# A change to a kernel

A Trainium2 kernel in Tile for eight cores. Each change is traced through the code before it is run; then its result is given, and at the end why.

## The inputs

From the reference program:

~~~python
kernel_name = 'mk_adaln_d1_jaxref_r8_816e53'
~~~

The reference program's inputs, by name, type and shape, before any split over the cores:

~~~text
L0_attn_x: bfloat16 [32, 256, 128]
L0_attn_W_q: bfloat16 [128, 1024]
L0_attn_W_k: bfloat16 [128, 1024]
L0_attn_W_v: bfloat16 [128, 1024]
L0_attn_W_gate: bfloat16 [128, 1024]
L0_attn_b_gate: bfloat16 [1024]
L0_attn_W_o: bfloat16 [1024, 128]
L0_ffn_shared_gate: bfloat16 [256, 128]
L0_ffn_shared_up: bfloat16 [256, 128]
L0_ffn_shared_down: bfloat16 [128, 256]
L0_ffn_gate_w: bfloat16 [8, 128, 256]
L0_ffn_up_w: bfloat16 [8, 128, 256]
L0_ffn_down_w: bfloat16 [8, 256, 128]
L0_ffn_router_w: bfloat16 [8, 128]
L0_ffn_routing_bias: bfloat16 [8]
L0_c: bfloat16 [32, 128]
L0_wmod: bfloat16 [128, 768]
~~~

## The kernel

This version passes the check below. Lines that stand in the diff are not repeated here, as marked.

~~~python
import contextlib
import concourse.bass as bass
from concourse import mybir
BF = mybir.dt.bfloat16
HF = mybir.dt.float16
F32 = mybir.dt.float32
F32R = mybir.dt.float32r
U32 = mybir.dt.uint32
ACT = mybir.ActivationFunctionType
OP = mybir.AluOpType
CORES = ("core_a", "core_b", "hbm")
def input_shard_spec():
    return {"L0_attn_x": (CORES, None, None), "L0_c": (CORES, None)}
def kernel(tc, ins, outs):
    nc = tc.nc
    out = outs[0]
    NB, T, D = 4, 256, 128
    NT = NB * 2
    NTOK = NB * T
    HP = 8
    NE = 9
    with contextlib.ExitStack() as ctx:
        const = ctx.enter_context(tc.sbuf_pool(name="const", bufs=1))
        work = ctx.enter_context(tc.sbuf_pool(name="work", bufs=2))
# ... lines 25 to 42 stand in the diff
        wo = load("wo", [128, HP, D], ins["L0_attn_W_o"].rearrange("(n p) d -> p n d", p=128), const)
        sg_n = load("sg_n", [128, 2, D], ins["L0_ffn_shared_gate"].rearrange("(n p) h -> p n h", p=128))
# ... lines 45 to 63 stand in the diff
        ident4 = const.tile([NB, NB], F32, name="ident4")
        tri(ident4[:], NB, OP.is_equal)
        ident = const.tile([128, 128], HF, name="ident")
        tri(ident[:], 128, OP.is_equal)
        mask = const.tile([128, 2, 128], HF, name="mask")
        tri(mask[:, 0, :], 128, OP.is_ge)
        tri(mask[:, 1, :], 128, OP.is_ge)
        tneg = const.tile([128, 128], HF, name="tneg")
        nc.gpsimd.tensor_scalar(out=tneg[:], in0=mask[:, 0, :], scalar1=1.0, scalar2=None, op0=OP.subtract)
        identb = const.tile([128, 128], BF, name="identb")
# ... lines 74 to 94 stand in the diff
        qt = const.tile([128, HP, NTOK], F32R, name="qt")
        kt = const.tile([128, HP, NTOK], F32R, name="kt")
        modT = const.tile([128, 6, NB], F32, name="modT")
        ca1 = const.tile([128, NB], F32, name="ca1")
        cb1 = const.tile([128, NB], F32, name="cb1")
# ... lines 100 to 112 stand in the diff
                                 start=True, stop=True)
# ... lines 114 to 145 stand in the diff
                    nc.tensor.matmul(pa[:, i, :], lhsT=L[:, i, ch], rhs=(tneg[:] if i % 2 == 0 else mask[:, 0, :]),
                                     start=True, stop=True)
                eq = early.tile([128, NTOK], F32, name="eq", bufs=2)
# ... lines 149 to 176 stand in the diff
                    nc.tensor.transpose(pw[:, n * 128:(n + 1) * 128], src[:, n, :], identb[:])
                nc.scalar.copy(dst[:, 8, :], pw[:, 0:256])
            pw = small.tile([128, 1024], BF, name="pw", tag="small")
            for n in range(2):
                nc.tensor.transpose(pw[:, n * 128:(n + 1) * 128], sd_n[:, n * 128:(n + 1) * 128], identb[:])
            nc.tensor.transpose(pw[:, 256:264], rw_n[:], identb[0:8, 0:8])
            nc.scalar.copy(dw[:, 8, :, :], pw[:, 0:256].rearrange("p (n h) -> p n h", n=2))
# ... lines 184 to 245 stand in the diff
            nc.vector.reciprocal(rl[:], lg[:])
            probs = work.tile([128, 2, 8], F32, name="probs")
            nc.vector.tensor_tensor(out=probs[:], in0=sl[:], in1=rl[:], op=OP.mult)
            top = work.tile([128, 2, 8], F32, name="top")
# ... lines 250 to 274 stand in the diff
                nc.scalar.copy(wt[:], pwt[:].rearrange("p i t -> p (i t)"))
                wd = dram.tile([8, 256], HF, name=f"wd{b}")
# ... lines 277 to 329 stand in the diff
~~~

## The check

Each version is built for the chip and then run in the instruction-level simulator with its race detector on. The run must end, and the outputs must be finite and agree with the reference within bounds. A version can fail by a data race, a semaphore race, a deadlock, NaN or inf, wrong values, a read of memory that it has not written, or a refusal by the build. The simulator fills memory that was never written with NaN and refuses most reads of bytes that still belong to an earlier tile. Tile gives a tile its slot at its first write; tiles of one tag take their slots in the order in which the code first writes them, while other ready work may be reordered; a deadlock over slots is found when the kernel is built. The race detector takes semaphore waits and drains, with what follows from them, as order. Queue order serves between TensorE's matmuls and transposes, except in the row-tile case below; on another engine it does not order a compute instruction's write after an earlier compute instruction's read, whatever the distance. It also counts as data races, when nothing orders them, two engines on one PSUM bank and 32-partition quadrant, reads included; two matmuls from different row tiles of one tiling mode into one bank and quadrant; and two Pool instructions in which different Q7 cores both read or both write the same 16 partitions, the cores being counted from each operand's start partition. A wait on an engine's compute instruction covers its earlier compute instructions. Most reads of SBUF or PSUM bytes last written under another tensor's name are refused, padding included.

## Change 1, to the kernel above

~~~diff
--- before.py
+++ after.py
@@ -25,18 +25,20 @@
         early_ctx = ctx.enter_context(contextlib.ExitStack())
         early = early_ctx.enter_context(tc.sbuf_pool(name="early", bufs=1))
         dram = ctx.enter_context(tc.tile_pool(name="dram", bufs=1, space=bass.MemoryType.DRAM))
+        c_sb = const.tile([NB, D], BF, name="c_sb")
+        nc.scalar.dma_start(out=c_sb[:], in_=ins["L0_c"][:, :])
         x_sb = const.tile([128, NB, 2, D], BF, name="x_sb")
         nc.sync.dma_start(out=x_sb[:], in_=ins["L0_attn_x"].rearrange("b (p n) d -> p b n d", n=2))
-        c_sb = const.tile([NB, D], BF, name="c_sb")
-        nc.scalar.dma_start(out=c_sb[:], in_=ins["L0_c"][:, :])
         wmod = early.tile([128, 768], BF, name="wmod")
         nc.scalar.dma_start(out=wmod[:], in_=ins["L0_wmod"][:, :])
         def load(name, shape, src, pool=early):
             t = pool.tile(shape, BF, name=name)
             nc.sync.dma_start(out=t[:], in_=src)
             return t
+        bgz = early.tile([128, 1024], BF, name="bgz")
+        nc.gpsimd.memset(bgz[:], 0.0)
         wg = load("wg", [128, 1024], ins["L0_attn_W_gate"][:, :])
-        bg = load("bg", [1, 1024], ins["L0_attn_b_gate"].rearrange("(o f) -> o f", o=1))
+        nc.sync.dma_start(out=bgz[0:1, :], in_=ins["L0_attn_b_gate"].rearrange("(o f) -> o f", o=1))
         wv = load("wv", [128, 1024], ins["L0_attn_W_v"][:, :])
         wq = load("wq", [128, 1024], ins["L0_attn_W_q"][:, :])
         wk = load("wk", [128, 1024], ins["L0_attn_W_k"][:, :])
@@ -45,19 +47,23 @@
         su_n = load("su_n", [128, 2, D], ins["L0_ffn_shared_up"].rearrange("(n p) h -> p n h", p=128))
         sd_n = load("sd_n", [128, 256], ins["L0_ffn_shared_down"][:, :])
         rw_n = load("rw_n", [8, D], ins["L0_ffn_router_w"][:, :])
-        rb = load("rb", [1, 8], ins["L0_ffn_routing_bias"].rearrange("(o f) -> o f", o=1), const)
+        rb = const.tile([128, 8], BF, name="rb")
+        nc.sync.dma_start(out=rb[:], in_=ins["L0_ffn_routing_bias"].rearrange("(o f) -> o f", o=1).to_broadcast([128, 8]))
         gw = const.tile([128, NE, 256], BF, name="gw")
         nc.sync.dma_start(out=gw[:, 0:8, :], in_=ins["L0_ffn_gate_w"].rearrange("e h i -> h e i"))
         uw = const.tile([128, NE, 256], BF, name="uw")
         nc.sync.dma_start(out=uw[:, 0:8, :], in_=ins["L0_ffn_up_w"].rearrange("e h i -> h e i"))
         dw = const.tile([128, NE, 2, D], BF, name="dw")
         nc.sync.dma_start(out=dw[:, 0:8, :, :], in_=ins["L0_ffn_down_w"].rearrange("e (n p) h -> p e n h", p=128))
-        ones_f = const.tile([128, 128], F32, name="ones_f")
+        ones_f = const.tile([128, 512], F32, name="ones_f")
         nc.vector.memset(ones_f[:], 1.0)
-        ones1 = const.tile([1, 128], HF, name="ones1")
-        nc.vector.memset(ones1[:], 1.0)
-        mhalf = const.tile([128, NT], F32, name="mhalf")
+        mhalf = const.tile([128, 4], F32, name="mhalf")
         nc.vector.memset(mhalf[:], -0.5)
+        warm = early.tile([128, 512], HF, name="warm")
+        nc.vector.memset(warm[:], 0.0)
+        row1 = const.tile([128, 128], HF, name="row1")
+        nc.vector.memset(row1[:], 0.0)
+        nc.vector.memset(row1[0:1, :], 1.0)
         def tri(t, n, op):
             nc.gpsimd.affine_select(out=t, in_=ones_f[0:n, 0:n], pattern=[[1, n]], compare_op=op, fill=0.0, base=0,
                                     channel_multiplier=-1)
@@ -74,21 +80,28 @@
         nc.gpsimd.tensor_copy(identb[:], ident[:])
         iota8 = const.tile([128, 8], F32, name="iota8")
         nc.gpsimd.iota(iota8[:], pattern=[[1, 8]], base=0, channel_multiplier=0, allow_small_or_imprecise_dtypes=True)
-        wmod32 = early.tile([128, 768], F32, name="wmod32")
-        nc.gpsimd.tensor_copy(wmod32[:, 0:256], wmod[:, 0:256])
-        nc.gpsimd.tensor_copy(wmod32[:, 256:768], wmod[:, 256:768])
-        def ln_stats(src, tag):
-            st = work.tile([128, 2, 6], F32, name="st" + tag)
-            mv = work.tile([128, 2, 2], F32, name="mv" + tag)
-            for i in range(2):
+        def ln(src, n, tag, act_slots):
+            st = work.tile([128, n, 6], F32, name="st" + tag)
+            mv = work.tile([128, n, 2], F32, name="mv" + tag)
+            for i in range(n):
                 nc.vector.bn_stats(out=st[:, i, :], in_=src(i))
-            for i in range(2):
+            for i in range(n):
                 nc.vector.bn_aggr(out=mv[:, i, :], in_=st[:, i, :])
-            var = work.tile([128, 2], F32, name="var" + tag)
+            rstd = work.tile([128, n], F32, name="rstd" + tag)
+            var = work.tile([128, n], F32, name="var" + tag)
             nc.vector.tensor_scalar(out=var[:], in0=mv[:, :, 1], scalar1=1e-5, scalar2=None, op0=OP.add)
-            rstd = work.tile([128, 2], F32, name="rstd" + tag)
-            nc.gpsimd.tensor_tensor(out=rstd[:], in0=var[:], in1=mhalf[:, 0:2], op=OP.pow)
-            return mv, rstd
+            nc.gpsimd.tensor_tensor(out=rstd[:], in0=var[:], in1=mhalf[:, 0:n], op=OP.pow)
+            xn = work.tile([128, n, D], HF, name="xn" + tag)
+            if act_slots:
+                nb = work.tile([128, n], F32, name="nb" + tag)
+                nc.vector.scalar_tensor_tensor(out=nb[:], in0=mv[:, :, 0], scalar=-1.0, in1=rstd[:], op0=OP.mult, op1=OP.mult)
+            for i in range(n):
+                if i in act_slots:
+                    nc.scalar.activation(xn[:, i, :], src(i), ACT.Identity, scale=rstd[:, i:i + 1], bias=nb[:, i:i + 1])
+                else:
+                    nc.vector.tensor_scalar(out=xn[:, i, :], in0=src(i), scalar1=mv[:, i, 0:1], scalar2=rstd[:, i:i + 1],
+                                            op0=OP.subtract, op1=OP.mult)
+            return xn
         hT = early.tile([128, NTOK], HF, name="hT")
         L = early.tile([128, NT, 1024], HF, name="L")
         v = const.tile([128, NT, 1024], HF, name="v")
@@ -100,13 +113,43 @@
         gab = const.tile([128, 2, NB, D], F32, name="gab")
         wog = const.tile([128, NB, HP, D], HF, name="wog")
         rwT = const.tile([128, 8], BF, name="rwT")
+        oTs = [const.tile([128, HP, 256], HF, name=f"oT{b}") for b in range(NB)]
+        def mask_all(sc):
+            nc.gpsimd.affine_select(out=sc, in_=sc, pattern=[[0, sc.shape[1]], [0, 2], [1, 128]], compare_op=OP.is_ge, fill=0.0,
+                                    base=0, channel_multiplier=-1)
+        def scores(b, hp, dst):
+            t0 = b * 256
+            for h in range(2):
+                r = slice(h * 64, h * 64 + 64)
+                o3 = dst(h).rearrange("p (a f) -> p a f", a=3)
+                nc.tensor.matmul(o3[:, 0:3:2, :], lhsT=kt[r, hp, t0:t0 + 128], rhs=qt[r, hp, t0:t0 + 256], start=True, stop=True)
+                nc.tensor.matmul(o3[:, 1, :], lhsT=kt[r, hp, t0 + 128:t0 + 256], rhs=qt[r, hp, t0 + 128:t0 + 256],
+                                 start=True, stop=True)
+        def attend(b, hp, sc, po):
+            for h in range(2):
+                c0 = hp * 128 + h * 64
+                s3 = sc[:, h, :].rearrange("p (a f) -> p a f", a=3)
+                nc.tensor.matmul(po[h * 64:h * 64 + 64, :], lhsT=v[:, 2 * b, c0:c0 + 64], rhs=s3[:, 0:3:2, :],
+                                 start=True, stop=False)
+                nc.tensor.matmul(po[h * 64:h * 64 + 64, 128:256], lhsT=v[:, 2 * b + 1, c0:c0 + 64], rhs=s3[:, 1, :],
+                                 start=False, stop=True)
+        mask4 = mask[:].rearrange("p a t -> p (a t)")
         with tc.psum_pool(name="big", bufs=3) as big, tc.psum_pool(name="small", bufs=2) as small:
+            def spin(n):
+                for _ in range(n):
+                    pw_ = big.tile([128, 512], F32, name="pw_", tag="big")
+                    nc.tensor.matmul(pw_[:], lhsT=warm[:, 0:128], rhs=warm[:], start=True, stop=True)
             cs = const.tile([NB, D], F32, name="cs")
             nc.scalar.activation(cs[:], c_sb[:], ACT.Silu)
+            wmod32 = early.tile([128, 768], F32, name="wmod32")
+            nc.scalar.copy(wmod32[:, 0:256], wmod[:, 0:256])
+            nc.scalar.copy(wmod32[:, 256:768], wmod[:, 256:768])
+            spin(6)
             pct = small.tile([128, 512], F32, name="pct", tag="small")
             nc.tensor.transpose(pct[:, 0:NB], cs[:], ident4[:])
             csT = const.tile([128, NB], F32, name="csT")
             nc.vector.tensor_copy(csT[:], pct[:, 0:NB])
+            spin(4)
             pmod = small.tile([128, 512], F32, name="pmod", tag="small")
             for j in range(6):
                 nc.tensor.matmul(pmod[:, j * NB:(j + 1) * NB], lhsT=wmod32[:, j * 128:(j + 1) * 128], rhs=csT[:],
@@ -114,32 +157,47 @@
             nc.vector.tensor_copy(modT[:], pmod[:, 0:24].rearrange("p (j b) -> p j b", j=6))
             nc.vector.tensor_scalar(out=ca1[:], in0=modT[:, 1, :], scalar1=1.0, scalar2=None, op0=OP.add)
             nc.vector.tensor_scalar(out=cb1[:], in0=modT[:, 4, :], scalar1=1.0, scalar2=None, op0=OP.add)
-            for b in range(NB):
-                mv, rstd = ln_stats(lambda i: x_sb[:, b, i, :], "a")
-                xn = work.tile([128, 2, D], HF, name="xn")
-                for i in range(2):
-                    eng = nc.vector if i == 0 else nc.gpsimd
-                    eng.tensor_scalar(out=xn[:, i, :], in0=x_sb[:, b, i, :], scalar1=mv[:, i, 0:1], scalar2=rstd[:, i:i + 1],
-                                      op0=OP.subtract, op1=OP.mult)
-                pt = small.tile([128, 2, 128], HF, name="pt", tag="small")
-                for i in range(2):
-                    nc.tensor.transpose(pt[:, i, :], xn[:, i, :], ident[:])
-                nc.vector.tensor_scalar(out=hT[:, b * 256:(b + 1) * 256].rearrange("d (p i) -> d i p", i=2), in0=pt[:],
-                                        scalar1=ca1[:, b:b + 1], scalar2=modT[:, 0, b:b + 1], op0=OP.mult, op1=OP.add)
+            for bp in range(2):
+                xn = ln(lambda i: x_sb[:, bp * 2 + i // 2, i % 2, :], 4, "a", (1, 3))
+                for j in range(2):
+                    b = bp * 2 + j
+                    spin(3)
+                    pt = small.tile([128, 2, 128], HF, name="pt", tag="small")
+                    for i in range(2):
+                        nc.tensor.transpose(pt[:, i, :], xn[:, j * 2 + i, :], ident[:])
+                    nc.scalar.activation(hT[:, b * 256:(b + 1) * 256].rearrange("d (p i) -> d i p", i=2), pt[:], ACT.Identity,
+                                         scale=ca1[:, b:b + 1], bias=modT[:, 0, b:b + 1])
             for i in range(NT):
                 pz = big.tile([128, 1024], F32, name="pz", tag="big")
                 lhs = hT[:, i * 128:(i + 1) * 128]
                 for n in range(2):
                     cols = slice(n * 512, (n + 1) * 512)
                     nc.tensor.matmul(pz[:, cols], lhsT=lhs, rhs=wg[:, cols], start=True, stop=False)
-                    nc.tensor.matmul(pz[:, cols], lhsT=ones1[:], rhs=bg[:, cols], start=False, stop=True)
+                for n in range(2):
+                    cols = slice(n * 512, (n + 1) * 512)
+                    nc.tensor.matmul(pz[:, cols], lhsT=row1[:], rhs=bgz[:, cols], start=False, stop=True)
                 nc.scalar.activation(L[:, i, :], pz[:], ACT.Softplus, scale=-1.0)
                 pv = big.tile([128, 1024], F32, name="pv", tag="big")
                 for n in range(2):
                     cols = slice(n * 512, (n + 1) * 512)
                     nc.tensor.matmul(pv[:, cols], lhsT=lhs, rhs=wv[:, cols], start=True, stop=True)
                 nc.vector.tensor_copy(v[:, i, :], pv[:])
-            for hp in range(HP):
+            pg = small.tile([128, 512], F32, name="pg", tag="small")
+            for gi, j in ((0, 2), (1, 5)):
+                nc.tensor.matmul(pg[0:NB, gi * 128:(gi + 1) * 128], lhsT=csT[:], rhs=wmod32[:, j * 128:(j + 1) * 128],
+                                 start=True, stop=True)
+            gs = early.tile([NB, 256], F32, name="gs")
+            nc.vector.tensor_copy(gs[:], pg[0:NB, 0:256])
+            hs = early.tile([NB, 256], F32, name="hs")
+            nc.gpsimd.tensor_scalar(out=hs[:], in0=gs[:], scalar1=0.0, scalar2=0.5, op0=OP.is_ge, op1=OP.subtract)
+            mag = early.tile([NB, 256], F32, name="mag")
+            nc.gpsimd.tensor_tensor(out=mag[:], in0=gs[:], in1=hs[:], op=OP.mult)
+            nc.gpsimd.tensor_scalar(out=mag[:], in0=mag[:], scalar1=4.0, scalar2=0.5, op0=OP.mult, op1=OP.max)
+            nc.gpsimd.tensor_tensor(out=mag[:], in0=mag[:], in1=hs[:], op=OP.mult)
+            gd = dram.tile([2, NB, D], F32, name="gd")
+            nc.sync.dma_start(out=gd[:].rearrange("g b d -> b g d"), in_=mag[:].rearrange("b (g d) -> b g d", g=2))
+            nc.sync.dma_start(out=gab[:], in_=gd[:].unsqueeze(0).to_broadcast([128, 2, NB, D]))
+            def decay(hp):
                 ch = slice(hp * 128, (hp + 1) * 128)
                 pa = big.tile([128, NT, 128], F32, name="pa", tag="big")
                 for i in range(NT):
@@ -149,28 +207,56 @@
                 nc.scalar.activation(eq[:], pa[:].rearrange("p i t -> p (i t)"), ACT.Exp, scale=-1.0)
                 ek = early.tile([128, NTOK], F32, name="ek", bufs=2)
                 nc.scalar.activation(ek[:], pa[:].rearrange("p i t -> p (i t)"), ACT.Exp)
+                return eq, ek
+            def qk(hp, eq, ek):
+                ch = slice(hp * 128, (hp + 1) * 128)
                 for w_, e_, dst in ((wq, eq, qt), (wk, ek, kt)):
                     pq = big.tile([128, 1024], F32, name="pq", tag="big")
                     for n in range(2):
                         cols = slice(n * 512, (n + 1) * 512)
                         nc.tensor.matmul(pq[:, cols], lhsT=w_[:, ch], rhs=hT[:, cols], start=True, stop=True)
                     nc.vector.tensor_tensor(out=dst[:, hp, :], in0=pq[:], in1=e_[:], op=OP.mult)
-            for gi, j in ((0, 2), (1, 5)):
-                pg = small.tile([128, 512], F32, name="pg", tag="small")
-                for b in range(NB):
-                    nc.tensor.matmul(pg[:, b * 128:(b + 1) * 128], lhsT=csT[:, b:b + 1].to_broadcast([128, 128]),
-                                     rhs=wmod32[:, j * 128:(j + 1) * 128], start=True, stop=True)
-                gs = early.tile([128, 512], F32, name="gs")
-                nc.scalar.copy(gs[:], pg[:])
-                hs = early.tile([128, 512], F32, name="hs")
-                nc.gpsimd.tensor_scalar(out=hs[:], in0=gs[:], scalar1=0.0, scalar2=0.5, op0=OP.is_ge, op1=OP.subtract)
-                mag = early.tile([128, 512], F32, name="mag")
-                nc.gpsimd.tensor_tensor(out=mag[:], in0=gs[:], in1=hs[:], op=OP.mult)
-                nc.gpsimd.tensor_scalar(out=mag[:], in0=mag[:], scalar1=4.0, scalar2=0.5, op0=OP.mult, op1=OP.max)
-                nc.gpsimd.tensor_tensor(out=gab[:, gi].rearrange("p b d -> p (b d)"), in0=mag[:], in1=hs[:], op=OP.mult)
-            for b in range(NB):
-                nc.gpsimd.tensor_tensor(out=wog[:, b], in0=wo[:], in1=gab[:, 0, b, :].unsqueeze(1).to_broadcast([128, HP, D]),
-                                        op=OP.mult)
+            def early_scores(hp):
+                out_ = []
+                for b in range(2):
+                    ps = big.tile([128, 2, 512], F32, name="ps", tag="big")
+                    scores(b, hp, lambda h: ps[:, h, 0:384])
+                    sc = early.tile([128, 2, 384], HF, name="sce", bufs=4)
+                    if b == 1 and hp % 2 == 0:
+                        nc.scalar.copy(sc[:], ps[:, :, 0:384])
+                        mask_all(sc[:, :, 0:256].rearrange("p h (a t) -> p h a t", a=2))
+                    else:
+                        nc.vector.tensor_tensor(out=sc[:, :, 0:256], in0=ps[:, :, 0:256],
+                                                in1=mask4.unsqueeze(1).to_broadcast([128, 2, 256]), op=OP.mult)
+                        nc.scalar.copy(sc[:, :, 256:384], ps[:, :, 256:384])
+                    out_.append(sc)
+                return out_
+            def early_attend(hp, scs):
+                po = small.tile([128, 2, 256], F32, name="po", tag="small")
+                for b in range(2):
+                    attend(b, hp, scs[b], po[:, b, :])
+                for b in range(2):
+                    nc.scalar.copy(oTs[b][:, hp, :], po[:, b, :])
+            E = {0: decay(0)}
+            E[1] = decay(1)
+            qk(0, *E[0])
+            S = {}
+            for hp in range(1, HP + 2):
+                if hp <= HP:
+                    S[hp - 1] = early_scores(hp - 1)
+                if hp >= 2:
+                    early_attend(hp - 2, S[hp - 2])
+                if hp + 1 < HP:
+                    E[hp + 1] = decay(hp + 1)
+                if hp < HP:
+                    qk(hp, *E[hp])
+                if hp == 1:
+                    for b in range(NB):
+                        nc.gpsimd.tensor_tensor(out=wog[:, b], in0=wo[:],
+                                                in1=gab[:, 0, b, :].unsqueeze(1).to_broadcast([128, HP, D]), op=OP.mult)
+                if hp == HP - 1:
+                    dummy = work.tile([1, 1], F32, name="dummy")
+                    nc.scalar.activation(dummy[:], ones_f[0:1, 0:1], ACT.Silu)
             for src, dst in ((sg_n, gw), (su_n, uw)):
                 pw = small.tile([128, 1024], BF, name="pw", tag="small")
                 for n in range(2):
@@ -184,62 +270,53 @@
             nc.scalar.copy(rwT[:], pw[:, 256:264])
         early_ctx.close()
         late = ctx.enter_context(tc.sbuf_pool(name="late", bufs=2, reuse_waits="tile"))
-        two = ctx.enter_context(tc.psum_pool(name="two", bufs=3, reuse_waits="tile"))
+        pA = ctx.enter_context(tc.psum_pool(name="pA", bufs=5, reuse_waits="tile"))
         one = ctx.enter_context(tc.psum_pool(name="one", bufs=1, reuse_waits="tile"))
-        def attention(b):
-            t0 = b * 256
-            oT = late.tile([128, HP, 256], HF, name="oT")
-            for hq in range(HP // 2):
-                po = one.tile([128, 2, 256], F32, name="po", tag="sm")
-                for hi in range(2):
-                    hp = hq * 2 + hi
-                    ps = two.tile([128, 2, 512], F32, name="ps", tag="two")
-                    for h in range(2):
-                        r = slice(h * 64, h * 64 + 64)
-                        o3 = ps[:, h, 0:384].rearrange("p (a f) -> p a f", a=3)
-                        nc.tensor.matmul(o3[:, 0:3:2, :], lhsT=kt[r, hp, t0:t0 + 128], rhs=qt[r, hp, t0:t0 + 256],
-                                         start=True, stop=True)
-                        nc.tensor.matmul(o3[:, 1, :], lhsT=kt[r, hp, t0 + 128:t0 + 256],
-                                         rhs=qt[r, hp, t0 + 128:t0 + 256], start=True, stop=True)
-                    sc = late.tile([128, 2, 384], HF, name="sc", bufs=4)
-                    nc.vector.tensor_tensor(out=sc[:, :, 0:256], in0=ps[:, :, 0:256],
-                                            in1=mask[:].rearrange("p a t -> p (a t)").unsqueeze(1).to_broadcast([128, 2, 256]), op=OP.mult)
-                    nc.scalar.copy(sc[:, :, 256:384], ps[:, :, 256:384])
-                    for h in range(2):
-                        c0 = hp * 128 + h * 64
-                        s3 = sc[:, h, :].rearrange("p (a f) -> p a f", a=3)
-                        nc.tensor.matmul(po[h * 64:h * 64 + 64, hi, :], lhsT=v[:, 2 * b, c0:c0 + 64], rhs=s3[:, 0:3:2, :],
-                                         start=True, stop=False)
-                        nc.tensor.matmul(po[h * 64:h * 64 + 64, hi, 128:256], lhsT=v[:, 2 * b + 1, c0:c0 + 64],
-                                         rhs=s3[:, 1, :], start=False, stop=True)
-                nc.scalar.copy(oT[:, hq * 2:hq * 2 + 2, :], po[:])
-            py = one.tile([128, 2, 128], F32, name="py", tag="sm")
+        def late_scores(b, hq):
+            res = []
+            for hi in range(2):
+                hp = hq * 2 + hi
+                ps = [pA.tile([128, 512], F32, name="ps", tag="A") for h in range(2)]
+                scores(b, hp, lambda h: ps[h][:, 0:384])
+                sc = late.tile([128, 2, 384], HF, name="sc", bufs=4)
+                for h in range(2):
+                    nc.vector.tensor_tensor(out=sc[:, h, 0:256], in0=ps[h][:, 0:256], in1=mask4, op=OP.mult)
+                    nc.scalar.copy(sc[:, h, 256:384], ps[h][:, 256:384])
+                res.append(sc)
+            return res
+        def late_attend(b, hq, scs):
+            po = one.tile([128, 2, 256], F32, name="po", tag="po")
+            for hi in range(2):
+                attend(b, hq * 2 + hi, scs[hi], po[:, hi, :])
+            nc.scalar.copy(oTs[b][:, hq * 2:hq * 2 + 2, :], po[:])
+        X2, H2T, H2W, PR, WT = {}, {}, {}, {}, {}
+        def chain0(b):
+            py = one.tile([128, 2, 128], F32, name="py", tag="misc")
             for i in range(2):
                 nc.tensor.matmul(py[:, i, :], lhsT=identb[:], rhs=x_sb[:, b, i, :], start=True, stop=False)
                 for hp in range(HP):
-                    nc.tensor.matmul(py[:, i, :], lhsT=oT[:, hp, :].rearrange("c (p i) -> c i p", i=2)[:, i, :],
+                    nc.tensor.matmul(py[:, i, :], lhsT=oTs[b][:, hp, :].rearrange("c (p i) -> c i p", i=2)[:, i, :],
                                      rhs=wog[:, b, hp, :], start=False, stop=(hp == HP - 1))
             x2 = work.tile([128, 2, D], F32, name="x2", bufs=NB)
             nc.scalar.copy(x2[:], py[:])
-            mv, rstd = ln_stats(lambda i: x2[:, i, :], "b")
-            xn2 = work.tile([128, 2, D], HF, name="xn2")
-            for i in range(2):
-                nc.gpsimd.tensor_scalar(out=xn2[:, i, :], in0=x2[:, i, :], scalar1=mv[:, i, 0:1], scalar2=rstd[:, i:i + 1],
-                                        op0=OP.subtract, op1=OP.mult)
-            pt = one.tile([128, 2, 128], HF, name="pt2", tag="sm")
+            X2[b] = x2
+            return ln(lambda i: x2[:, i, :], 2, "b", ())
+        def chain1(b, xn2):
+            pt = one.tile([128, 2, 128], HF, name="pt2", tag="misc")
             for i in range(2):
                 nc.tensor.transpose(pt[:, i, :], xn2[:, i, :], ident[:])
             h2T = work.tile([128, 256], HF, name="h2T")
             nc.scalar.activation(h2T[:], pt[:].rearrange("p i t -> p (i t)"), ACT.Identity, scale=cb1[:, b:b + 1],
                                  bias=modT[:, 3, b:b + 1])
-            pr = one.tile([128, 2, 8], F32, name="pr", tag="sm")
-            for i in range(2):
-                nc.tensor.matmul(pr[:, i, :], lhsT=h2T[:, i * 128:(i + 1) * 128], rhs=rwT[:], start=True, stop=False)
-                nc.tensor.matmul(pr[:, i, :], lhsT=ones1[:], rhs=rb[:], start=False, stop=True)
-            z0 = work.tile([128, 2, 8], F32, name="z0")
-            nc.vector.tensor_scalar(out=z0[:], in0=pr[:], scalar1=0.0, scalar2=1e-20, op0=OP.is_equal, op1=OP.mult)
+            H2T[b] = h2T
+        def chain2(b):
+            h2T = H2T[b]
+            pr = one.tile([128, 2, 8], F32, name="pr", tag="misc")
+            for i in range(2):
+                nc.tensor.matmul(pr[:, i, :], lhsT=h2T[:, i * 128:(i + 1) * 128], rhs=rwT[:], start=True, stop=True)
             lg = work.tile([128, 2, 8], F32, name="lg")
-            nc.vector.tensor_tensor(out=lg[:], in0=pr[:], in1=z0[:], op=OP.add)
+            nc.vector.tensor_tensor(out=lg[:], in0=pr[:], in1=rb[:].unsqueeze(1).to_broadcast([128, 2, 8]), op=OP.add)
+            nc.vector.tensor_scalar(out=lg[:], in0=lg[:], scalar1=1e-30, scalar2=None, op0=OP.add)
             sl = work.tile([128, 2, 8], F32, name="sl")
             nc.scalar.activation(sl[:], lg[:], ACT.Silu)
             rl = work.tile([128, 2, 8], F32, name="rl")
@@ -250,25 +327,31 @@
             idx = work.tile([128, 2, 8], U32, name="idx")
             for i in range(2):
                 nc.vector.max(out=top[:, i, :], in_=probs[:, i, :])
+            for i in range(2):
                 nc.vector.max_index(out=idx[:, i, :], in_max=top[:, i, :], in_values=probs[:, i, :])
-            idf = work.tile([128, 2, 2], F32, name="idf")
-            nc.vector.tensor_copy(idf[:], idx[:, :, 0:2])
             ssum = work.tile([128, 2], F32, name="ssum")
             nc.vector.tensor_tensor(out=ssum[:], in0=top[:, :, 0], in1=top[:, :, 1], op=OP.add)
             rs = work.tile([128, 2], F32, name="rs")
             nc.vector.reciprocal(rs[:], ssum[:])
+            idf = work.tile([128, 2, 2], F32, name="idf")
+            nc.vector.tensor_copy(idf[:], idx[:, :, 0:2])
             s2 = work.tile([128, 2, 2], F32, name="s2")
             nc.vector.tensor_tensor(out=s2[:], in0=top[:, :, 0:2], in1=rs[:].unsqueeze(2).to_broadcast([128, 2, 2]), op=OP.mult)
-            wr = work.tile([128, 2, 2, 8], F32, name="wr")
-            for i in range(2):
-                for j in range(2):
-                    nc.gpsimd.tensor_scalar(out=wr[:, j, i, :], in0=iota8[:], scalar1=idf[:, i, j:j + 1],
-                                            scalar2=s2[:, i, j:j + 1], op0=OP.is_equal, op1=OP.mult)
+            wr = work.tile([128, 4, 8], F32, name="wr")
+            nc.vector.tensor_tensor(out=wr[:], in0=iota8[:].unsqueeze(1).to_broadcast([128, 4, 8]),
+                                    in1=idf[:].rearrange("p i j -> p (i j)").unsqueeze(2).to_broadcast([128, 4, 8]), op=OP.is_equal)
+            nc.vector.tensor_tensor(out=wr[:], in0=wr[:],
+                                    in1=s2[:].rearrange("p i j -> p (i j)").unsqueeze(2).to_broadcast([128, 4, 8]), op=OP.mult)
             wtok = work.tile([128, 2, 8], HF, name="wtok")
-            nc.gpsimd.tensor_tensor(out=wtok[:], in0=wr[:, 0], in1=wr[:, 1], op=OP.add)
+            w4 = wr[:].rearrange("p (i j) e -> p i j e", j=2)
+            nc.vector.tensor_tensor(out=wtok[:], in0=w4[:, :, 0, :], in1=w4[:, :, 1, :], op=OP.add)
+            WT[b] = wtok
+        def chain3(b, fast):
+            wtok, h2T = WT[b], H2T[b]
             h2w = late.tile([128, 8, 256], HF, name="h2w")
-            if b < NB - 1:
-                pwt = one.tile([8, 2, 128], HF, name="pwt", tag="sm")
+            H2W[b] = h2w
+            if not fast:
+                pwt = one.tile([8, 2, 128], HF, name="pwt", tag="misc")
                 for i in range(2):
                     nc.tensor.transpose(pwt[:, i, :], wtok[:, i, :], ident[:])
                 wt = work.tile([8, 256], HF, name="wt")
@@ -277,53 +360,110 @@
                 nc.sync.dma_start(out=wd[:], in_=wt[:])
                 wb = late.tile([128, 8, 256], HF, name="wb")
                 nc.sync.dma_start(out=wb[:], in_=wd[:].unsqueeze(0).to_broadcast([128, 8, 256]))
-                nc.gpsimd.tensor_tensor(out=h2w[:], in0=wb[:], in1=h2T[:].unsqueeze(1).to_broadcast([128, 8, 256]), op=OP.mult)
+                for eh in range(2):
+                    es = slice(eh * 4, eh * 4 + 4)
+                    nc.gpsimd.tensor_tensor(out=h2w[:, es, :], in0=wb[:, es, :],
+                                            in1=h2T[:].unsqueeze(1).to_broadcast([128, 4, 256]), op=OP.mult)
             else:
-                for eh in range(2):
-                    pwb = two.tile([128, 4, 256], F32, name="pwb", tag="two")
-                    for e in range(4):
+                for eh in range(4):
+                    pwb = pA.tile([128, 2, 256], F32, name="pwb", tag="A")
+                    for e in range(2):
                         for i in range(2):
                             nc.tensor.matmul(pwb[:, e, i * 128:(i + 1) * 128],
-                                             lhsT=wtok[:, i, eh * 4 + e:eh * 4 + e + 1].to_broadcast([128, 128]),
+                                             lhsT=wtok[:, i, eh * 2 + e:eh * 2 + e + 1].to_broadcast([128, 128]),
                                              rhs=ident[:], start=True, stop=True)
-                    nc.vector.tensor_tensor(out=h2w[:, eh * 4:eh * 4 + 4, :], in0=pwb[:],
-                                            in1=h2T[:].unsqueeze(1).to_broadcast([128, 4, 256]), op=OP.mult)
-            return x2, h2T, h2w
-        def ffn(b, x2, h2T, h2w):
-            pd = one.tile([128, 2, 128], F32, name="pd", tag="pd")
-            order = [8, 0, 1, 2, 3, 4, 5, 6, 7]
-            for n_, e in enumerate(order):
-                pgu = two.tile([128, 2, 2, 256], F32, name="pgu", tag="two")
-                usrc = h2T[:] if e == 8 else h2w[:, e, :]
+                    nc.vector.tensor_tensor(out=h2w[:, eh * 2:eh * 2 + 2, :], in0=pwb[:],
+                                            in1=h2T[:].unsqueeze(1).to_broadcast([128, 2, 256]), op=OP.mult)
+        PD = {}
+        def gateup(b, e, n_):
+            h2T = H2T[b]
+            usrc = h2T[:] if e == 8 else H2W[b][:, e, :]
+            pg = pA.tile([128, 2, 256], F32, name="pg", tag="A")
+            for n in range(2):
+                nc.tensor.matmul(pg[:, n, :], lhsT=gw[:, e, n * 128:(n + 1) * 128], rhs=h2T[:], start=True, stop=True)
+            sg = late.tile([128, 2, 256], HF, name="sg", bufs=4)
+            nc.scalar.activation(sg[:], pg[:], ACT.Silu)
+            pu = pA.tile([128, 2, 256], F32, name="pu", tag="A")
+            for n in range(2):
+                nc.tensor.matmul(pu[:, n, :], lhsT=uw[:, e, n * 128:(n + 1) * 128], rhs=usrc, start=True, stop=True)
+            gu = late.tile([128, 2, 256], HF, name="gu", bufs=4)
+            if b >= 2 and e in (1, 4, 7):
+                ub = late.tile([128, 2, 256], HF, name="ub", bufs=2)
+                nc.scalar.copy(ub[:], pu[:])
+                nc.vector.tensor_tensor(out=gu[:], in0=ub[:], in1=sg[:], op=OP.mult)
+            else:
+                nc.vector.tensor_tensor(out=gu[:], in0=pu[:], in1=sg[:], op=OP.mult)
+            return gu
+        def down(b, e, gu, n_):
+            if n_ == 0:
+                PD[b] = one.tile([128, 2, 128], F32, name="pd", tag="pd")
+            pd = PD[b]
+            for i in range(2):
                 for n in range(2):
-                    nc.tensor.matmul(pgu[:, 0, n, :], lhsT=gw[:, e, n * 128:(n + 1) * 128], rhs=h2T[:], start=True, stop=True)
-                for n in range(2):
-                    nc.tensor.matmul(pgu[:, 1, n, :], lhsT=uw[:, e, n * 128:(n + 1) * 128], rhs=usrc, start=True, stop=True)
-                sg = late.tile([128, 2, 256], HF, name="sg", bufs=4)
-                nc.scalar.activation(sg[:], pgu[:, 0], ACT.Silu)
-                gu = late.tile([128, 2, 256], HF, name="gu", bufs=4)
-                nc.vector.tensor_tensor(out=gu[:], in0=pgu[:, 1], in1=sg[:], op=OP.mult)
-                for i in range(2):
-                    for n in range(2):
-                        nc.tensor.matmul(pd[:, i, :], lhsT=gu[:, n, i * 128:(i + 1) * 128], rhs=dw[:, e, n, :],
-                                         start=(n_ == 0 and n == 0 and i == 0), stop=(n_ == 8 and n == 1 and i == 1),
-                                         skip_group_check=True)
+                    nc.tensor.matmul(pd[:, i, :], lhsT=gu[:, n, i * 128:(i + 1) * 128], rhs=dw[:, e, n, :],
+                                     start=(n_ == 0 and n == 0 and i == 0), stop=(n_ == 8 and n == 1 and i == 1),
+                                     skip_group_check=True)
+        ov = out.rearrange("(r b) (q n) d -> b q r (n d)", r=8, n=2)
+        def finish(b):
             gy2 = work.tile([128, 2, 128], F32, name="gy2")
-            nc.vector.tensor_tensor(out=gy2[:], in0=pd[:], in1=gab[:, 1, b, :].unsqueeze(1).to_broadcast([128, 2, 128]),
+            nc.vector.tensor_tensor(out=gy2[:], in0=PD[b][:], in1=gab[:, 1, b, :].unsqueeze(1).to_broadcast([128, 2, 128]),
                                     op=OP.mult)
             y = work.tile([128, 2, D], BF, name="y", bufs=NB)
-            nc.gpsimd.tensor_tensor(out=y[:], in0=gy2[:], in1=x2[:], op=OP.add)
+            eng = nc.vector if b == NB - 1 else nc.gpsimd
+            eng.tensor_tensor(out=y[:], in0=gy2[:], in1=X2[b][:], op=OP.add)
             ev = late.tile([128, 8, 2 * D], BF, name="ev", bufs=NB)
             with tc.collective(replica_groups=[list(range(8))], shared_outs=[ev[:]], sems=1) as cc:
                 (recv,) = cc.sems
                 inc = cc.remote_dma_broadcast_einops(ev[:], y[:].rearrange("p i d -> p (i d)"), remote_sem=recv,
                                                      repeat="R p f -> S p R f")
                 cc.wait_inc(recv, inc, acquire=[ev[:]])
-            ov = out.rearrange("(r b) (q n) d -> b q r (n d)", r=8, n=2)
             nc.sync.dma_start(out=ov[b], in_=ev[:])
-        st = {}
-        for b in range(NB + 1):
-            if b < NB:
-                st[b] = attention(b)
-            if b > 0:
-                ffn(b - 1, *st[b - 1])
+        ORDER = [8, 0, 1, 2, 3, 4, 5, 6, 7]
+        sidework = {}
+        SC, XN = {}, {}
+        def att_a(b, hq):
+            def f():
+                SC[b, hq] = late_scores(b, hq)
+            return f
+        def att_b(b, hq):
+            return lambda: late_attend(b, hq, SC[b, hq])
+        def c0(b):
+            def f():
+                XN[b] = chain0(b)
+            return f
+        def c1(b):
+            return lambda: chain1(b, XN[b])
+        def c2(b):
+            return lambda: chain2(b)
+        def c3(b, fast=False):
+            return lambda: chain3(b, fast)
+        c0(0)()
+        att_a(2, 0)()
+        c1(0)()
+        c2(0)()
+        gu8 = gateup(0, 8, 0)
+        att_a(2, 1)()
+        att_b(2, 0)()
+        c0(1)()
+        c3(0, True)()
+        side = {
+            0: {0: [c1(1)], 1: [att_a(2, 2), att_b(2, 1)], 2: [c2(1)], 3: [c3(1)], 4: [att_a(2, 3), att_b(2, 2)],
+                6: [att_a(3, 0), att_b(2, 3)], 8: [c0(2)]},
+            1: {0: [att_a(3, 1), att_b(3, 0)], 1: [c1(2)], 2: [c2(2)], 3: [att_a(3, 2), att_b(3, 1)], 4: [c3(2)],
+                5: [att_a(3, 3), att_b(3, 2)], 7: [att_b(3, 3)], 8: [c0(3)]},
+            2: {0: [c1(3)], 1: [c2(3)], 2: [c3(3)]},
+            3: {},
+        }
+        pend = None
+        for b in range(NB):
+            for n_, e in enumerate(ORDER):
+                gu = gu8 if (b == 0 and n_ == 0) else gateup(b, e, n_)
+                if pend is not None:
+                    down(*pend)
+                    if pend[3] == 8:
+                        finish(pend[0])
+                pend = (b, e, gu, n_)
+                for f in side[b].get(n_, ()):
+                    f()
+        down(*pend)
+        finish(NB - 1)
~~~

### Trace

1. Hunks in order.
 - Loads: `c_sb` moves first; `bg` becomes zeroed `bgz` [128,1024]; `rb` becomes a broadcast [128,8]; `ones1` becomes `row1` [128,128]; `warm` is new.
 - `ln` replaces `ln_stats` and also normalises; `wmod32` moves to ScalarE.
 - `oTs`, `mask_all`, `scores` and `attend` are new; `spin` writes unread `big` tiles.
 - The stage-one loop handles batches in pairs; the bias matmuls are regrouped; `pg` and the gates go through DRAM tile `gd` to `gab`.
 - `decay`/`qk` are pipelined with `early_scores`/`early_attend` for batches 0 and 1.
 - Late PSUM becomes `pA` (5) plus `po`, `misc`, `pd`; attention, chains and ffn interleave through `side`.

2. PSUM count. `big` has three slots of 1024 fp32, two banks each, and `small` has two: 8 banks. Late: `pA` five tiles of 512 fp32, `one` three tags with bufs=1: 8 banks. Both fit exactly.

3. SBUF, padded to 32 bytes, may be near the limit.
 - `const`: `qt`+`kt` 65536, `v` 16384, `oTs` 16384, `gw`+`uw`+`dw` 13824, `wog` 8192, `gab` 4096, `x_sb`+`wo`+`ones_f` 6144, the rest 2656: about 133216.
 - `early`: `L` 16384, `eq`+`ek` 16384, four weights 8192, `sce` 4*1536=6144, `wmod32` 3072, `gs`/`hs`/`mag` 3072, `bgz` 2048, `hT` 2048, `wmod` 1536, `warm` 1024, natives 1792: 61696.
 - `work`: doubled tags 9344, `x2` 4096, `y` 2048: 15488.
 - The sum is 210400, against about 208 KiB. It fits by about 2.5 KiB. `late` is 49152, below the `early` bytes it follows.

4. Bias path. Are rows 1 to 127 of `bgz` written? `nc.gpsimd.memset(bgz[:], 0.0)` writes all, then the DMA writes row 0 under the same name. `row1` is zero except row 0, so the K=128 product is the bias. Each `pz` half is its own bank, so `start=True` on half 1 does not clear half 0. K is now 128 throughout, the same row tile as the `wg` matmul.

5. `spin`. `pw_` is never read. Its slot's next writer may be another `pw_`, `pz` or `pv`, all K=128 TensorE; queue order serves. `warm` is memset first. Nothing fails.

6. `ln`. With act_slots (1,3), `nb` = -mean*rstd, and Identity with `scale=rstd`, `bias=nb` equals the VectorE form. `mhalf` has four columns and n is at most 4. The bias and scale are [128,1] SBUF pointers, which ScalarE takes.

7. Gates. `pg[0:NB, gi*128:...]` receives two groups with `start=True` in one bank. The second clears bits, not data, and the first is complete; per the Trainium skill's PSUM page the data stays. `gs` [4,256] feeds Pool ops starting at partition 0, all in core 0's share. `gd` is filled as g,b,d and broadcast into `gab` [128,2,4,128]; the DRAM tile gives the read its wait. `wog` reads `gab` afterwards.

8. Score row tiles. Do partitions 0-63 and 64-127 write one bank? Early, `ps[:, h, 0:384]` steps 2 KiB per h; late, h has its own `pA` tile. The banks differ. A slot is rewritten only after its VectorE/ScalarE readers.

9. Attend. h writes partitions 0-63 or 64-127; b=1's `start=True` at columns 256-511 comes after b=0's group ended on those quadrants. The `start=False` matmul adds at columns 128-255, whose bits are set. Both halves are read only after all of them.

10. Early slot order. `sce` has four slots: hp=1 takes two, hp=2 two, then attend(0) is traced, and hp=3 takes the freed pair. At hp=9 only attend(7) remains. `eq`: E0, E1, qk(0); at hp=1 decay(2) takes E0's slot, already read. No cycle appears.

11. `mask_all`. For b=1 and even hp, ScalarE copies the unmasked scores to fp16, then Pool fills the p>t part with zero. The condition t-p>=0 matches `tri`, and the view is [128,2,2,128], masking blocks 0 and 1, the diagonal ones. Can the unmasked part exceed fp16's range? Those entries carry growing exponentials, which the multiply path held in fp32 until zeroed. A select discards an inf instead of multiplying it, so the output stays finite; an inf on the way would depend on the drawn gate values, which are not visible. This stays open as a risk.

12. Late slots. `sc`, four slots: (2,0), (2,1), att_b(2,0), then (2,2), att_b(2,1), (2,3), att_b(2,2), (3,0), att_b(2,3), and so on; each allocation follows the attend that frees it. c0(2) at trip 8 of batch 0 follows att_b(2,3) at 6; c0(3) at trip 8 of batch 1 follows att_b(3,3) at 7. `oTs` is complete each time.

13. Cross-batch tiles. `h2T` has two slots: c1(2) runs at batch 1, trip 1, after batch 0's last gateup; c1(3) at batch 2, trip 0, likewise. `h2w` for batch 3 is written at batch 2, trip 2. `misc` runs py, pt2, pr, pwt, each read before the next. `pd`: batch b+1's first `down` comes after `finish(b)`.

14. Router. `rb` is broadcast to all partitions; adding 1e-30 removes zero before the reciprocal. `wr` index i*2+j matches `w4`; `wtok` sums over j. In `chain3` the fast path's two experts by 256 columns fill one bank, with eight experts in four trips. `lg` reads one PSUM operand only.

15. Ending. `ub` evacuates `pu` to fp16 before the product, the same value rounded. `finish` keeps the collective and its wait; the last batch's add moves to VectorE with SBUF operands. `dummy` reads a written cell.

16. No certain fault emerges. The riskiest new access is the unmasked fp16 copy in `early_scores`; the select `fill=0.0` in `mask_all` closes it for the outputs. The expectation is a pass, with an inf on the way as the leading alternative.

Verdict before the run: it passes the check (chance of passing: 69 in 100).

### Result

The version produced NaN or inf.

~~~text
concourse.bass_interp.WorkerFailure: Worker process crashed during simulation: 1 (exit code 1), 2 (exit code 1), 3 (exit code 1), 4 (exit code 1), 5 (exit code 1), 6 (exit code 1), 7 (exit code 1), 8 (exit code 1)
Worker 1 raised bass_rust.NonfiniteError: sce_445 has 16207 nonfinite elements, 24.72991943359375%
(The other workers' errors are in this exception's `raised`, and on stderr.)
~~~

## Trying a fix

Step 11 found it: the unmasked fp16 copy overflows. `sce_445` is an `sce` tile, and 16207 at 24.73% means 65536 elements, the [128,2,2,128] view `mask_all` reads. The repair must mask while the scores are still fp32, and narrow only afterwards.

~~~diff
--- before.py
+++ after.py
@@ -56,5 +56,5 @@
         dw = const.tile([128, NE, 2, D], BF, name="dw")
         nc.sync.dma_start(out=dw[:, 0:8, :, :], in_=ins["L0_ffn_down_w"].rearrange("e (n p) h -> p e n h", p=128))
-        ones_f = const.tile([128, 512], F32, name="ones_f")
+        ones_f = const.tile([128, 128], F32, name="ones_f")
         nc.vector.memset(ones_f[:], 1.0)
         mhalf = const.tile([128, 4], F32, name="mhalf")
@@ -115,6 +115,6 @@
         rwT = const.tile([128, 8], BF, name="rwT")
         oTs = [const.tile([128, HP, 256], HF, name=f"oT{b}") for b in range(NB)]
-        def mask_all(sc):
-            nc.gpsimd.affine_select(out=sc, in_=sc, pattern=[[0, sc.shape[1]], [0, 2], [1, 128]], compare_op=OP.is_ge, fill=0.0,
+        def mask_all(sc, src):
+            nc.gpsimd.affine_select(out=sc, in_=src, pattern=[[0, sc.shape[1]], [0, 2], [1, 128]], compare_op=OP.is_ge, fill=0.0,
                                     base=0, channel_multiplier=-1)
         def scores(b, hp, dst):
@@ -224,6 +224,9 @@
                     sc = early.tile([128, 2, 384], HF, name="sce", bufs=4)
                     if b == 1 and hp % 2 == 0:
-                        nc.scalar.copy(sc[:], ps[:, :, 0:384])
-                        mask_all(sc[:, :, 0:256].rearrange("p h (a t) -> p h a t", a=2))
+                        scf = early.tile([128, 2, 256], F32, name="scf")
+                        nc.scalar.copy(scf[:], ps[:, :, 0:256])
+                        nc.scalar.copy(sc[:, :, 256:384], ps[:, :, 256:384])
+                        mask_all(sc[:, :, 0:256].rearrange("p h (a t) -> p h a t", a=2),
+                                 scf[:].rearrange("p h (a t) -> p h a t", a=2))
                     else:
                         nc.vector.tensor_tensor(out=sc[:, :, 0:256], in0=ps[:, :, 0:256],
~~~

The growing entries now stay in fp32, which the multiply path already needed, and the select drops them before fp16 is written. `scf` adds 2048 bytes per partition; `ones_f`, used only to 128 columns, returns 1536, so the traced total is 210912 of about 212,800. The single `scf` slot waits only for the earlier select, so no cycle arises. The remaining risk is a fault in the late phase that the crash hid. Chance of passing: 82 in 100.

The patched version passed the check.

The run confirms that the patched version passes, though not on a chip. It cures the fault: the selected-away scores never enter fp16. The message names no instruction, so the view is inferred. The single `scf` slot makes each copy into it wait for the select that read the previous one. The `ones_f` hunk was not tested alone. No other printed place calls `mask_all`.

## Why change 1 failed

The deciding rule is the message's: a nonfinite value that a select reads from an intermediate tile fails the run, even where its `fill=0.0` discards it. Before the change, the multiply by the mask on fp32 PSUM scores protected these lines. No kept value is shown to overflow, so the failing version's output is likely finite (not run). On a chip this would likely do no harm: only the checker objects.

The trace in hindsight. Step 11 found the place and asked the right question, then left it: "an inf on the way would depend on the drawn gate values, which are not visible". Step 16 then let `fill=0.0` close it "for the outputs", though the check also counts inf on the way.

What the printed code showed: in the old path the only unmasked copy to fp16 covered block 2, columns 256 to 384. `L` is a softplus, positive, summed over up to 128 tokens by the `mask` and `tneg` matmuls, so the exponent difference across a masked pair can be large. A softplus near 0.69 per token (a gate input near zero) would pass fp16's range, 65504, whose logarithm is about 11, after about 16 tokens for a product of unit size, and no printed line scales the decay down. The step should have estimated that.

The other steps show no second fault: the patched version passed with the lines they cover unchanged, except for the size of `ones_f` and the new `scf`. Step 3's total was not contradicted by the run, which reached simulation.

To carry over. When a change moves a mask from before a narrowing write to after it, bound the values about to be masked against the narrow dtype, since this check refuses inf that a later select reads from an intermediate tile, even if the select discards it.
